# A change to a kernel

A Trainium2 kernel in raw Bass. Each change is traced through the code before it is run; then its result is given, and at the end why.

## The inputs

The reference program's inputs, by name, type and shape:

~~~text
x: float32 [8, 256, 256]
cond_64: float32 [8, 64]
fside_16xSxS_0: float32 [16, 256, 256]
mask_BxS_bk0: bool [8, 256]
L0_cond_wt: float32 [8, 256]
L0_cond_wg: float32 [8, 64]
L0_cond_w_gate: float32 [8, 256, 128]
L0_cond_w_up: float32 [8, 256, 128]
L0_cond_w_down: float32 [8, 128, 256]
L0_cond_sw_gate: float32 [256, 256]
L0_cond_sw_up: float32 [256, 256]
L0_cond_sw_down: float32 [256, 256]
L0_ffn_Wg: float32 [256, 8]
L0_ffn_bg: float32 [8]
L0_ffn_W1: float32 [8, 256, 512]
L0_ffn_b1: float32 [8, 512]
L0_ffn_W2: float32 [8, 512, 256]
L0_ffn_b2: float32 [8, 256]
L1_cond_g_in: float32 [256]
L1_cond_null_attn_bias: float32 [16]
L1_cond_Wq: float32 [256, 1024]
L1_cond_Wkv: float32 [256, 128]
L1_cond_Wo: float32 [1024, 256]
L1_cond_g_out: float32 [256]
L1_ffn_gate_w: float32 [16, 256]
L1_ffn_expert_bias: float32 [16]
L1_ffn_w1: float32 [16, 128, 256]
L1_ffn_b1: float32 [16, 128]
L1_ffn_w2: float32 [16, 256, 128]
L1_ffn_b2: float32 [16, 256]
L1_ffn_w3: float32 [16, 128, 256]
L1_ffn_b3: float32 [16, 128]
L1_ffn_sw1: float32 [256, 256]
L1_ffn_sb1: float32 [256]
L1_ffn_sw2: float32 [256, 256]
L1_ffn_sb2: float32 [256]
L1_ffn_sw3: float32 [256, 256]
L1_ffn_sb3: float32 [256]
~~~

## The kernel

This version passes the check below. Parts that the changes do not touch are left out, as marked.

~~~python
from contextlib import ExitStack
import concourse.bass as bass
from concourse import mybir
F32 = mybir.dt.float32
F16 = mybir.dt.float16
I32 = mybir.dt.int32
U32 = mybir.dt.uint32
U8 = mybir.dt.uint8
ALU = mybir.AluOpType
ACT = mybir.ActivationFunctionType
AX_X = mybir.AxisListType.X
P = 128
BATCH, SEQ, DIM = 8, 256, 256
# ... lines 14 to 19 left out
PAIR = 2
DEEP = 3
ROWS_DEEP = 2 * PAIR * DEEP
HEADS, DH = 16, 64
QT = SEQ // P
KEYS0, KEYS1 = 1 + P, 1 + SEQ
# ... lines 26 to 29 left out
KEYS = KEYS0 + KEYS1
# ... lines 31 to 39 left out
ZROW = DIM + 8
# ... lines 41 to 47 left out
def wait(eng, sem, value):
    if not isinstance(value, int) or value > 0:
        eng.wait_ge(sem, value)
def steps(eng, n, body, lead, lag, first=RING, by=RING):
# ... lines 52 to 60 left out
def one(ap, i):
    return ap[:, bass.ds(i, 1), :].rearrange("p o n -> p (o n)")
# ... lines 63 to 73 left out
        self.before = list(ring.count)
# ... lines 75 to 77 left out
        self.after = list(ring.count)
class Stage:
    def __init__(self, sem, name, experts, src, loads, eps):
        self.name, self.E, self.NT, self.src, self.loads, self.eps = name, experts, slot_tiles(experts), src, loads, eps
# ... lines 82 to 136 left out
class Attention:
    def __init__(self, sem, loads):
# ... lines 139 to 148 left out
        self.bias_ready = sem("c_bias_ready")
# ... lines 150 to 162 left out
        self.bm_ready = sem("c_bm_ready")
# ... lines 164 to 176 left out
def build(nc, io):
    ctx = ExitStack()
    with ctx:
# ... lines 180 to 189 left out
        x2 = sb("x2", [P, TT, DIM])
# ... lines 191 to 203 left out
        c_wq, c_wkv, c_vT, c_wo, c_bias = carve(region_ac, [2048, 256, SEQ, 2048, HEADS * KEYS])
# ... lines 205 to 207 left out
        c_bias = c_bias.rearrange("p (h n) -> p h n", h=HEADS)
        b_w1, b_w2, b_b1, b_b2 = carve(region_bd, [RING * 1024, 8192, 32, 2048])
        b_w1 = b_w1.rearrange("p (r n) -> p r n", r=RING)
        b_w2 = b_w2.rearrange("p (e k n) -> p e k n", e=8, k=4)
        b_b1 = b_b1.rearrange("p (e n) -> p e n", e=8)
        b_b2 = b_b2.rearrange("p (e n) -> p e n", e=8)
        d_w13, d_w2, d_s13, d_s2, d_b13, d_b2, d_sb13, c_kT, _, d_wr = carve(
            region_bd, [8192, 4096, 1024, 512, 32, 4096, 4, KEYS1 + 1, 2 * P, DEEP * PAIR * 2 * KD * P])
        c_x2b = d_w13[:, 6144:8192]
        d_w13 = d_w13.rearrange("p (e k n) -> p e k n", e=16, k=KD)
        d_w2 = d_w2.rearrange("p (e n) -> p e n", e=16)
        d_s13 = d_s13.rearrange("p (k n) -> p k n", k=KD)
        d_s2 = d_s2.rearrange("p (k n) -> p k n", k=2)
        d_b13 = d_b13.rearrange("p (j e) -> p j e", j=2)
        d_stage, d_tmp = carve(d_wr, [2 * 2 * QT * ZROW, 960])
        stage_zero = d_stage[:, 0:ZROW]
        stage_flat = d_stage
        d_stage = d_stage.rearrange("p (r c i n) -> p r c i n", r=2, c=2, i=QT)
        t_raw, t_key, t_tmp, t_oh, t_top, t_den, t_pos, t_dest, t_cmp, t_cnt, t_val, t_row = carve(
            d_tmp, [32, 32, 64, 64, 4, 4, 32, 8, 256, 64, 64, 64])
        t_dest = t_dest.bitcast(U32).rearrange("p (r n) -> p r n", r=2)
        d_wr = d_wr.rearrange("p (r n) -> p r n", r=DEEP * PAIR)
        c_x1, c_x2a = carve(d_b2, [8 * PIECE, 8 * PIECE])
        d_b2 = d_b2.rearrange("p (e n) -> p e n", e=16)
        d_free, d_hT, d_parts = carve(region_ac, [KD * TOKENS, 2 * CHUNKS * QUAD * P, KEPT * 2 * QUAD * P])
        rows, inner, ys, gat = carve(work, [ROWS_DEEP * DIM, 2560, RING * DIM, 2048])
        d_rows = rows[:, 0:ROWS * ZROW].rearrange("p (r n) -> p r n", r=ROWS)
        rows = rows.rearrange("p (r n) -> p r n", r=ROWS_DEEP)
        xr = rows[:, ROWS:ROWS + RING, :]
        sum_rows = rows[:, 0:2 * SUMMED, :].rearrange("p (t c) n -> p t c n", c=2)
        xrT = inner[:, 0:512]
        b_xT, b_hT = carve(inner, [512, 2048])
        xT, hT = carve(inner, [DEEP * PAIR * DIM, RING * PAIR * P])
        logitsT = hT.rearrange("p (r n) -> p r n", r=2)
        xT = xT.rearrange("p (r i k n) -> p r i k n", r=DEEP, i=PAIR, k=KD)
        hT = hT.rearrange("p (r i n) -> p r i n", r=RING, i=PAIR)
        b_xT = b_xT.rearrange("p (r k n) -> p r k n", r=2, k=KD)
        b_hT = b_hT.rearrange("p (r n) -> p r n", r=RING)
        xrT = xrT.rearrange("p (r k n) -> p r k n", r=2, k=KD)
        gat_flat = gat
        rt_a, rt_b = Route(carve, gat), Route(carve, inner[:, 512:2560])
        eq_tile = ys[:, 0:768].bitcast(F16)
        eq_row = work[:, 0:TT * P].bitcast(F16).rearrange("p (k n) -> p k n", k=2 * TT)
        ys = ys.rearrange("p (r n) -> p r n", r=RING)
        d_ys = gat.rearrange("p (r n) -> p r n", r=ROWS)
        gat = gat.rearrange("p (r c n) -> p r c n", r=RING, c=2)
        (c_xn, c_xnT, c_qr, c_bm, c_sc, c_p, c_nullo, c_oT, c_mp, c_small, c_gat, c_v, c_rec) = carve(
            work, [512, 1024, 512, 4 * KEYS, 2 * KEYS, 4 * KEYS, DIM, 3 * SEQ, KEYS, 24, 1024, 2 * QT * DH, 4])
        c_gat = c_gat.rearrange("p (r c n) -> p r c n", r=QT, c=2)
        c_xn = c_xn.rearrange("p (i n) -> p i n", i=QT)
        c_xnT = c_xnT.rearrange("p (o k n) -> p o k n", o=2, k=KD)
        c_qr = c_qr.rearrange("p (r n) -> p r n", r=2)
        c_v = c_v.rearrange("p (r j n) -> p r j n", r=2, j=QT)
        c_x1 = c_x1.rearrange("p (r b n q) -> p r b n q", r=2, b=4, q=32)
        c_x2 = [t.rearrange("p (r a n q) -> p r a n q", r=2, a=4, q=32)[:, r, :, :, :] for t in (c_x2a, c_x2b) for r in range(2)]
        c_bm = c_bm.rearrange("p (r n) -> p r n", r=4)
        c_sc = c_sc.rearrange("p (r n) -> p r n", r=2)
        c_p = c_p.rearrange("p (r o n) -> p r o n", r=2, o=2)
        c_oT = c_oT.rearrange("p (r n) -> p r n", r=3)
# ... lines 267 to 272 stand in the diff
        inv_c = sb("inv_c", [P, 2, 48])
        slot_u = sb("slot_u", [P, 2 * TT], U32)
        home_f = sb("home_f", [P, 48])
        gates = sb("gates", [P, 2, TT])
        len_te = slot_tiles(16) + 1
        tile_tab = sb("tile_tab", [1, 2, len_te], I32)
        tile_expert, tile_start = tile_tab[:, 0, :], tile_tab[:, 1, :]
        d_sel = sb("d_sel", [P, 2, TT])
        id_d = sb("id_d", [P, 2, TT])
        region_of = sb("region_of", [P, 16])
        tile_col = sb("tile_col", [P, 3])
        ramp = sb("ramp", [P, 20])
        d_hot = sb("d_hot", [P, 2, 80], F16)
        ident = sb("ident", [P, P])
        before16 = sb("before16", [P, P], F16)
        ones16 = sb("ones16", [P, P], F16)
        iota_p16 = sb("iota_p16", [P, P], F16)
        iota_t = sb("iota_t", [P, 48])
        iota_128 = sb("iota_128", [P, 48])
        token_id1 = sb("token_id1", [P, 2, TT])
        past_row = sb("past_row", [P, 48])
        rank8 = sb("rank8", [P, 16])
        not_first = sb("not_first", [P, 8, TT])
        ones_f = sb("ones_f", [P, P])
        a_wt = sb("a_wt", [P, KD, 8])
        b_wg = sb("b_wg", [P, KD, 8])
        b_bg = sb("b_bg", [P, 8])
        d_gw = sb("d_gw", [P, KD, 16])
        d_eb = sb("d_eb", [P, 16])
        condT = sb("condT", [64, BATCH])
        a_wgT = sb("a_wgT", [64, 8])
        cg = sb("cg", [64, BATCH, 8])
        lg_g = sb("lg_g", [P, BATCH, 8])
        g_in = sb("g_in", [P, KD])
        d_sb2 = sb("d_sb2", [P, DIM])
        g_out = sb("g_out", [P, DIM])
        nvb = sb("nvb", [P, DH])
        nv2 = sb("nv2", [P, 1])
        nk2 = sb("nk2", [P, 1])
        nullb = sb("nullb", [P, HEADS])
        mask8 = sb("mask8", [P, BATCH, SEQ], U8)
        in_stats = sb("in_stats", [P, QT, 6])
        in_mv = sb("in_mv", [P, QT, 2])
        in_rstd = sb("in_rstd", [P, QT])
        in_shift = sb("in_shift", [P, QT])
        out_stats = sb("out_stats", [P, QT, 6])
        out_mv = sb("out_mv", [P, QT, 2])
        out_rstd = sb("out_rstd", [P, QT])
        out_shift = sb("out_shift", [P, QT])
        minus_half = sb("minus_half", [P, QT])
        psX = ctx.enter_context(nc.psum_tensor("psX", [P, 512], F32))
        psH = ctx.enter_context(nc.psum_tensor("psH", [P, 2, 512], F32))
        psHT = ctx.enter_context(nc.psum_tensor("psHT", [P, 2, 512], F32))
        psS = (psH, psHT)
        route_raw, route_key, route_tmp = (psH[:, 0, a:a + 32] for a in (400, 432, 464))
        psY = ctx.enter_context(nc.psum_tensor("psY", [P, 512], F32))
        psL = ctx.enter_context(nc.psum_tensor("psL", [P, 512], F32))
        psM = ctx.enter_context(nc.psum_tensor("psM", [P, 512], F32))
# ... lines 331 to 348 left out
        def dram_tile(dram, t):
            return by_tile(dram)[bass.ds(t, 1), :, :].rearrange("o p d -> (o p) d")
# ... lines 351 to 375 left out
        def stage(name, experts, src, loads, eps):
            s = Stage(sem, name, experts, src, 16 * loads, eps)
# ... lines 378 to 397 left out
        fB = ffn("bf", B.NT, 512, 4, "gelu", st=B,
                 w_in=lambda j, k, r: b_w1[:, r, (k * 4 + j) * P:(k * 4 + j + 1) * P],
                 w_out=lambda j, e: b_w2[:, bass.ds(e, 1), j, :].rearrange("p o n -> p (o n)"),
                 b_in=lambda e: one(b_b1, e).unsqueeze(2).to_broadcast([P, 4, P]), b_out=lambda e: one(b_b2, e))
        fD = ffn("df", D.NT, 256, 1, "silu", st=D,
                 w_in=lambda j, k, t: d_wr[:, t % (DEEP * PAIR), k * 2 * P + j * P:k * 2 * P + (j + 1) * P],
                 w_out=lambda j, e: one(d_w2, e), b_in=lambda j, e: d_b13[:, j, bass.ds(e, 1)], b_out=lambda e: one(d_b2, e))
# ... lines 405 to 417 left out
        D.shared = shared("ds", D.tokT_ready, QUAD // QT, d_x_of, d_hT, d_parts, d_s13, d_s2, d_sb13)
# ... lines 419 to 422 left out
        fA.w_ring, fA.w_of = a_wr, lambda e: a_gu[:, bass.ds(e, 1), :, :].rearrange("p o k n -> p (o k n)")
        fD.w_ring, fD.w_of = d_wr, lambda e: d_w13[:, bass.ds(e, 1), :, :].rearrange("p o k n -> p (o k n)")
# ... lines 425 to 430 left out
        class Experts:
# ... lines 432 to 434 left out
            def fetch(self, s0, o):
                if live(s0, o, self.f.n):
                    self.eng.reg_load(self.registers[o % self.depth], tile_expert[0:1, bass.ds(s0 + o, 1)])
# ... lines 438 to 756 left out
        def load_broadcast(eng, dst, name, s):
            ap = dst.rearrange("p a n -> p (a n)") if dst.ndim == 3 else dst
# ... lines 759 to 816 left out
        def ask_w1(eng, experts, f, s0, o):
            experts.fetch(s0, o)
            e = experts.of(o)
            eng.dma_start(b_w1[:, o % RING, :], io["b_w1"][bass.ds(e, 1), :, :].rearrange("o p n -> (o p) n")
# ... lines 821 to 868 left out
        def dve_ffn_pairs(dve, f):
# ... lines 870 to 885 left out
            def results(p):
                n, stored = len(f.tiles(p)), f.st.slots_stored
                dve.wait_ge(f.y_mm, p + 1)
                if f.st is D:
                    dst = d_ys[:, PAIR * (p % RING):PAIR * (p % RING) + n, :]
# ... lines 891 to 893 left out
                else:
                    dst = ys[:, PAIR * (p % 2):PAIR * (p % 2) + n, :]
                    if p >= 2:
                        wait_dma(dve, stored, 0, p - 2)
                if f.b_out is None:
                    nc.vector.tensor_copy(dst, pair_y[p % 2][:, 0:n, :]).then_inc(f.y_out, 1)
                else:
                    for t in f.tiles(p):
                        i = t % PAIR
                        last = nc.vector.tensor_tensor(dst[:, i, :], pair_y[p % 2][:, i, :], f.b_out(experts.of(t)), ALU.add)
# ... lines 904 to 965 left out
        def dve_second_choice(dve, st, first):
# ... lines 967 to 973 left out
            v.tensor_tensor(sc, lg, w1[:, part].unsqueeze(2).to_broadcast([P, m, E]), ALU.subtract).then_inc(st.exp_wanted, 1)
        def dve_route(dve, st):
# ... lines 976 to 1013 left out
            done(v.tensor_tensor(base_e, end_e, nt_e, ALU.subtract))
# ... lines 1015 to 1024 left out
            done(v.tensor_tensor(slot_f, slot_f, st.rt.row_f, ALU.subtract))
# ... lines 1026 to 1088 left out
        def pool_gather_rows(pool, st, first, last):
# ... lines 1090 to 1094 left out
            for t in range(first, last):
# ... lines 1096 to 1100 left out
                pool.indirect_dma_start(out=slot_rows(f, t), out_offset=None, in_=st.src,
                                        in_offset=bass.IndirectOffsetOnAxis(ap=inv[:, t:t + 1], axis=0)).then_inc(landed, 16)
        def pool_scatter_rows(pool, st, t):
# ... lines 1104 to 1106 left out
            pool.indirect_dma_start(out=st.pair_dram, out_offset=bass.IndirectOffsetOnAxis(ap=home[:, t:t + 1], axis=0),
                                    in_=ys[:, t % RING, :], in_offset=None).then_inc(st.slots_stored.sems[t % RING], 16)
        def pool_scatter_results(pool, st):
            f = st.ffn
            for t in range(st.NT):
# ... lines 1112 to 1114 left out
                pool.indirect_dma_start(out=st.pair_dram, out_offset=bass.IndirectOffsetOnAxis(ap=home[:, t:t + 1], axis=0),
                                        in_=d_ys[:, t % ROWS, :], in_offset=None).then_inc(st.slots_stored.sems[t % ROWS], 16)
        def sp_load_rows(sp, st):
# ... lines 1118 to 1121 left out
            for t in range(f.n):
# ... lines 1123 to 1128 left out
                sp.dma_start(d_rows[:, t % ROWS, :], d_in[bass.ds(row, P), :]).then_inc(f.loaded.sems[t % ROWS], 16)
# ... lines 1130 to 1154 left out
        def pool_gather_results(pool, st):
            pool.wait_ge(st.routed, st.all_routed)
            wait_dmas(pool, st.slots_stored)
            for t in range(TT):
                if t >= RING:
                    pool.wait_ge(st.combined, t - RING + 1)
                for c in range(2):
                    pool.indirect_dma_start(out=gat[:, t % RING, c, :], out_offset=None, in_=st.slot_dram,
                                            in_offset=bass.IndirectOffsetOnAxis(ap=slot_u[:, c * TT + t:c * TT + t + 1], axis=0)
                                            ).then_inc(st.gathered.sems[t % RING], 16)
        def pair_rows(st, t):
            pairs = st.pair_dram[0:PAIRS, :].rearrange("(c t p) d -> t p c d", c=2, p=P)
            return pairs[bass.ds(t, 1), :, :, :].rearrange("o p c d -> (o p) c d")
# ... lines 1168 to 1178 left out
        C = Attention(sem, 16 * 5)
        first_pair = Use(tokens_stored, 1)
        C.blocks_stored = Use(RingOf((tokens_stored, 0, 2)), NPAIR * BATCH)
        C.blocks_loaded = Use(RingOf((tokens_stored, 2, 4)), NPAIR * BATCH)
# ... lines 1183 to 1196 left out
        def pe_scores(pe, p, j, b):
# ... lines 1198 to 1201 left out
            for i, (a, z) in enumerate(((0, KEYS0), (KEYS0, KEYS))):
# ... lines 1203 to 1323 left out
                    pe_z_counts(pe, b - 2, route_key)
                if j == 7 and last:
                    pe_z_turn(pe, b - 1)
                if j == 5 and not last:
                    pe_kv(pe, b + 1, 1 - odd)
                if j == 7 and not last:
                    pe_v_turn(pe, b + 1)
                over = (j + 3) // NPAIR
                if not (last and over):
                    pe_queries(pe, p + 3, (j + 3) % NPAIR, (odd + over) % 2, b + over)
                if j == 4 and not last:
                    pe_rows(pe, b + 1)
                if s >= 1 and j != 5:
                    pe_out(pe, s - 1, (s - 1) % NPAIR, (s - 1) // NPAIR)
        def batches(eng, batch):
            for b in range(BATCH):
                batch(eng, b, b % 2, b == 0, b == BATCH - 1)
        def pe_attention(pe):
            pe_null(pe)
            pe_keep_clock(pe, 64)
            pe_rows(pe, 0)
            pe_kv(pe, 0, 0)
            pe_queries(pe, 0, 0, 0, 0)
            pe_queries(pe, 1, 1, 0, 0)
            pe_v_turn(pe, 0)
            pe_scores(pe, 0, 0, 0)
            pe_queries(pe, 2, 2, 0, 0)
            batches(pe, pe_batch)
            pairs = NPAIR * BATCH
            for j in range(NPAIR - LAG, NPAIR):
                pe_sum(pe, pairs - NPAIR + j, j, BATCH - 1)
                if j == NPAIR - LAG:
                    pe_z_logits(pe, BATCH - 2, psX)
                pe_out(pe, pairs - NPAIR + j - 1, j - 1, BATCH - 1)
            pe_out(pe, pairs - 1, NPAIR - 1, BATCH - 1)
        def act_rowsT(act, b, odd):
            act.wait_ge(C.xn_turned, b + 1)
            wait(act, C.kv_mm, b - 1)
            for k in range(KD):
                nc.scalar.activation(c_xnT[:, odd, k, :], rows_x[:, k, :, :].rearrange("p i n -> p (i n)"), ACT.Identity,
                                     scale=g_in[:, k:k + 1]).then_inc(C.xnT_ready, 1)
        def act_normal_rows(act, b):
            act.wait_ge(C.in_shifted, b + 1)
            wait(act, C.xn_turned, b)
            for i in range(QT):
                nc.scalar.activation(c_xn[:, i, :], one(x2[:, :, :], 2 * b + i), ACT.Identity, scale=in_rstd[:, i:i + 1],
                                     bias=in_shift[:, i:i + 1]).then_inc(C.xn_ready, 1)
        def act_out(act, b):
            act.wait_ge(C.out_shifted, b + 1)
            for i in range(QT):
                row = one(acc[:, :, :], 2 * b + i)
                nc.scalar.activation(row, row, ACT.Identity, scale=out_rstd[:, i:i + 1], bias=out_shift[:, i:i + 1]).then_inc(C.z_step, 1)
        def act_kv(act, b):
            act.wait_ge(C.kv_mm, b + 1)
            wait(act, C.s_mm, 8 * b)
            for half in (slice(0, DH), slice(DH, P)):
                nc.scalar.copy(c_kT[half, 1:KEYS1].rearrange("p (i b k) -> p i b k", i=QT, b=4),
                               keys_values_x[0:DH, :].rearrange("p (i k b) -> p i b k", i=QT, b=4)).then_inc(C.kvT_ready, 1)
# ... lines 1382 to 1390 stand in the diff
            wait(act, C.s_mm, k - 1)
            nc.scalar.mul(c_qr[:, j % 2, :], psY[:, 0:SEQ], -(float(DH) ** -0.5)).then_inc(C.qr_ready, 1)
        def act_exp(act, p, j, o):
            act.wait_ge(C.score_ready, 2 * p + ORDER.index(o) + 1)
            wait(act, C.blocks_turned, 3 * (p - 2) + ORDER.index(o) + 1)
            for i, (a, z) in enumerate(((0, KEYS0), (KEYS0, KEYS))):
                nc.scalar.activation(c_p[:, j % 2, o, a:z], c_sc[:, o, a:z], ACT.Exp, scale=-1.0,
                                     bias=c_min[:, o, i:i + 1], accum_out=c_sum[:, j % 2, o, i:i + 1]
                                     ).then_inc(C.p_ready, 1)
        def act_load_d(act, p):
            if p < 8:
                act.dma_start(d_w2[:, 2 * p:2 * p + 2, :], io["d_w2"][:, 2 * p:2 * p + 2, :]).then_inc(D.weights_loaded, 16)
            elif p < 12:
                dst, name = ((d_s13, "d_s13"), (d_s2, "d_s2"), (d_sb13, "d_sb13"), (d_b13, "d_b13"))[p - 8]
                act.dma_start(dst, io[name]).then_inc(D.weights_loaded, 16)
        def act_load_pairs(act, b):
            wait(act, B.combined, 2 * b)
            for i in range(QT):
                act.dma_start(c_gat[:, i, :, :], pair_rows(B, 2 * b + i)).then_inc(C.pairs_loaded, 16)
        def act_zT(act, b):
            act.wait_ge(D.tok_turned, b + 1)
            nc.scalar.copy(acc[:, QT * b:QT * b + QT, :].rearrange("p i n -> p (i n)"), psX[:, :]).then_inc(D.tokT_ready, 1)
        def act_dispatch_end(act):
            sh = D.shared
            act_shared_keep(act, sh, 0)
            act_zT(act, BATCH - 1)
            act_shared_keep(act, sh, 1)
            act_shared_keep(act, sh, 2)
            act.wait_ge(D.exp_wanted, 1)
            nc.scalar.activation(d_sel[:, :, :], d_sel[:, :, :], ACT.Sigmoid).then_inc(D.exp_done, 1)
            nc.scalar.activation(in_mv[:, :, 0], in_mv[:, :, 0], ACT.Silu).then_inc(D.exp_done, 1)
            act_shared_keep(act, sh, 3)
        def act_batch(act, b, odd, first, last):
            for j in range(NPAIR):
                p = 8 * b + j
# ... lines 1426 to 1449 stand in the diff
            nc.scalar.activation(a_wgT[:, :], a_wgT[:, :], ACT.Exp)
            act_normal_rows(act, 0)
            act_rowsT(act, 0, 0)
            act_kv(act, 0)
            act_mask(act, 0)
            act_queries(act, 0, 0)
            act_queries(act, 1, 1)
            act_queries(act, 2, 2)
            for o in ORDER:
                act_exp(act, 0, 0, o)
            batches(act, act_batch)
            act_out(act, BATCH - 1)
        def dve_first_batch(dve):
            for i, landed in enumerate((first_pair.sems[0], C.pairs_loaded)):
                row = x2[:, i, :]
                dve.wait_ge(landed, first_pair.after[0] if i == 0 else 16)
                nc.vector.scalar_tensor_tensor(out=row, in0=c_gat[:, i, 0, :], scalar=gates[:, 0, i:i + 1], in1=row,
                                               op0=ALU.mult, op1=ALU.add).then_inc(B.combine_step, 1)
                dve.wait_ge(B.combine_step, i + 1)
                nc.vector.scalar_tensor_tensor(out=row, in0=c_gat[:, i, 1, :], scalar=gates[:, 1, i:i + 1], in1=row,
                                               op0=ALU.mult, op1=ALU.add).then_inc(B.combined, 1)
                dve.wait_ge(B.combined, i + 1)
                nc.vector.bn_stats(in_stats[:, i, :], row).then_inc(C.row_step, 1)
        def dve_row_stats(dve, b):
            for i in range(QT):
                nc.vector.bn_stats(in_stats[:, i, :], one(x2[:, :, :], 2 * b + i)).then_inc(C.row_step, 1)
        def dve_row_moments(dve, b):
            wait(dve, C.in_shifted, b)
            for i in range(QT):
                nc.vector.bn_aggr(in_mv[:, i, :], in_stats[:, i, :]).then_inc(C.row_step, 1)
        def dve_row_variances(dve, b):
            dve.wait_ge(C.row_step, 4 * b + 4)
            wait(dve, C.xn_ready, 2 * b)
            nc.vector.tensor_scalar(in_rstd[:, :], in_mv[:, :, 1:2].rearrange("p i o -> p (i o)"), LN_EPS, None, ALU.add
                                    ).then_inc(C.var_done, 1)
        def dve_v(dve, b):
            dve.wait_ge(C.v_turned, b + 1)
            wait(dve, C.pv_mm, 8 * (b - 1))
            nc.vector.scalar_tensor_tensor(out=c_v[:, b % 2, :, :], in0=values_x, scalar=1.0,
                                           in1=nvb[:, :].unsqueeze(1).to_broadcast([P, QT, DH]), op0=ALU.mult, op1=ALU.subtract
                                           ).then_inc(C.v_ready, 1)
        def dve_scores_wait(dve, p):
            dve.wait_ge(C.s_mm, p + 1)
            dve.wait_ge(C.bm_ready, 2 * p + 2)
        def dve_scores(dve, p, j, o):
            if p > 0:
                dve.wait_ge(C.p_ready, 4 * (p - 1) + 2 * ORDER.index(o) + 2)
            for i, (a, z) in enumerate(((0, KEYS0), (KEYS0, KEYS))):
                last = nc.vector.tensor_tensor_reduce(c_sc[:, o, a:z], psS[j % 2][:, o, a:z], c_bm[:, 2 * (j % 2) + o, a:z], 1.0, -LOWEST,
                                                      ALU.add, ALU.min, c_min[:, o, i:i + 1])
            last.then_inc(C.score_ready, 1)
        def dve_sums(dve, p, j):
            dve.wait_ge(C.p_ready, 4 * p + 4)
            wait(dve, C.blocks_turned, 3 * p)
            nc.vector.reciprocal(c_rec, c_sum[:, j % 2, :, :].rearrange("p o i -> p i o")).then_inc(C.rec_done, 1)
        def dve_recs(dve, p):
            dve.wait_ge(C.rec_done, p + 1)
            for i in range(QT):
# ... lines 1508 to 1614 left out
        def dve_tables(dve):
# ... lines 1616 to 1620 left out
            settling(v.tensor_tensor(c_e, psM[:, 32:48], region_of[:, :], ALU.subtract))
# ... lines 1622 to 1633 left out
            settling(v.tensor_tensor(st, end, nt, ALU.subtract))
# ... lines 1635 to 1648 left out
            v.tensor_copy(tile_tab[0:1, :, 0:48], psL[0:1, 0:96].rearrange("p (j a) -> p j a", j=2)).then_inc(D.routed, 1)
            own, first, keep, dump = home_f[:, :], t_row[:, 0:48], inv_c[:, 0, :], inv_c[:, 1, :]
            settling(v.tensor_scalar(own, psL[:, 48:96], tile_col[:, 0:1], None, ALU.add))
            dve_settled(dve)
            settling(v.tensor_tensor(first, own, psL[:, 96:144], ALU.is_ge))
            settling(v.tensor_tensor(keep, own, psL[:, 144:192], ALU.is_lt))
            dve_settled(dve)
            settling(v.tensor_tensor(keep, keep, first, ALU.mult))
            dve_settled(dve)
            v.scalar_tensor_tensor(out=dump, in0=keep, scalar=0.0, in1=past_row[:, :], op0=ALU.is_equal, op1=ALU.mult
                                   ).then_inc(D.routed, 1)
            dve.wait_ge(D.routed, 2)
        def dve_gates_d(dve):
            v, den = nc.vector, home_f[:, 0:TT]
            dve.wait_ge(D.exp_done, 1)
            settling(v.tensor_tensor(den, d_sel[:, 0, :], d_sel[:, 1, :], ALU.add))
            dve_settled(dve)
            settling(v.tensor_scalar(den, den, D.eps, None, ALU.add))
            dve_settled(dve)
            settling(v.reciprocal(den, den))
            dve_settled(dve)
            settling(v.tensor_tensor(gates[:, :, :], d_sel[:, :, :], den.unsqueeze(1).to_broadcast([P, 2, TT]), ALU.mult))
            dve_settled(dve)
        def dve_dispatch(dve, b, j, last):
            if j == 1 and b >= 3:
                dve_dest(dve, b - 3, route_key)
                dve_counted(dve, b - 3)
            if j == 3 and b >= 2:
                dve_key(dve, b - 2, route_raw, in_psum)
                dve_best(dve, b - 2, 0, in_psum)
            if j == 5 and b >= 2:
                dve_onehot(dve, b - 2, 0, in_psum)
                dve_best(dve, b - 2, 1, in_psum)
            if j == (5 if last else 7) and b >= 2:
                dve_onehot(dve, b - 2, 1, in_psum)
                dve_chosen(dve, b - 2, in_psum)
            if j == 7 and last:
                dve_dest(dve, b - 2, route_key)
                dve_counted(dve, b - 2)
        def dve_batch(dve, b, odd, first, last):
            for j in range(NPAIR):
                p = 8 * b + j
                s = p - LAG
                more = not (last and j == NPAIR - 1)
                dve_blocks(dve, p, j, ORDER[0])
                if j == 0 and not first:
                    dve_v(dve, b)
                if more:
                    dve_scores_wait(dve, p + 1)
                    dve_scores(dve, p + 1, j + 1, ORDER[0])
                if s >= 0:
                    dve_o(dve, s, s % NPAIR)
                dve_blocks(dve, p, j, ORDER[1])
                dve_sums(dve, p, j)
                dve_recs(dve, p)
                if j == 5 and not first:
                    dve_out_raw(dve, b - 1)
# ... lines 1706 to 1712 stand in the diff
                    dve_row_moments(dve, b + 1)
                    dve_row_variances(dve, b + 1)
                if j == 5 and not first:
                    dve.wait_ge(C.out_raw, 2 * b)
                    dve_out_stats(dve, b - 1)
                    dve.wait_ge(C.out_step, 4 * b - 2)
                    dve_out_moments(dve, b - 1)
                    dve_out_variances(dve, b - 1)
        def dve_attention(dve):
            dve.wait_ge(fB.y_out, B.NT)
            for a in (0, KEYS1):
                nc.vector.tensor_copy(c_kT[:, a:a + 1], nk2[:, :]).then_inc(C.kT_fixed, 1)
            dve.wait_ge(C.kT_fixed, 2)
            dve.wait_ge(x_loaded, 16)
            dve_first_batch(dve)
            dve.wait_ge(C.row_step, 2)
            dve_row_moments(dve, 0)
            dve_row_variances(dve, 0)
            settling(nc.vector.tensor_scalar(d_hot[:, 0, 0:16], region_of[:, :], 1.0 / P, None, ALU.mult))
            dve.wait_ge(C.null_mm, 1)
            nc.vector.tensor_copy(c_nullo, psM[:, 0:DIM]).then_inc(C.null_mm, 1)
            dve.wait_ge(C.null_mm, 2)
            dve_v(dve, 0)
            dve_scores_wait(dve, 0)
            for o in ORDER:
                dve_scores(dve, 0, 0, o)
            batches(dve, dve_batch)
            for j in range(NPAIR - LAG, NPAIR):
                dve_o(dve, NPAIR * (BATCH - 1) + j, j)
            dve_key(dve, BATCH - 2, psX, in_sbuf)
            dve_out_raw(dve, BATCH - 1)
            dve.wait_ge(C.out_raw, 2 * BATCH)
            dve_out_stats(dve, BATCH - 1)
            dve.wait_ge(C.out_step, 4 * BATCH - 2)
            dve_out_moments(dve, BATCH - 1)
            dve_out_variances(dve, BATCH - 1)
            for c in range(2):
                dve_best(dve, BATCH - 2, c, in_sbuf)
                dve_onehot(dve, BATCH - 2, c, in_sbuf)
            dve_chosen(dve, BATCH - 2, in_sbuf)
            dve_dest(dve, BATCH - 2, psM)
            dve_counted(dve, BATCH - 2)
            dve_key(dve, BATCH - 1, psL, in_sbuf)
            for c in range(2):
                dve_best(dve, BATCH - 1, c, in_sbuf)
                dve_onehot(dve, BATCH - 1, c, in_sbuf)
            dve_chosen(dve, BATCH - 1, in_sbuf)
            dve_dest(dve, BATCH - 1, psM)
            dve_tables(dve)
            dve_gates_d(dve)
        def pool_bm(pool, b, p, j, o):
# ... lines 1764 to 1770 stand in the diff
            else:
                pool.wait_ge(C.weighted, 4 * b - 4 + h)
            if h > 0 and h % 2 == 0:
                pool.wait_ge(B.combine_step, 2 * b + h // 2)
        def pool_pairs(pool, b, h):
            if h > 0:
                i, c = divmod(h - 1, 2)
                row = one(x2[:, :, :], 2 * b + i)
                pool.tensor_tensor(row, row, c_gat[:, i, c, :], ALU.add).then_inc(B.combined if c else B.combine_step, 1)
            if h < 2 * QT:
                i, c = divmod(h, 2)
                result, gate = c_gat[:, i, c, :], gates[:, c, bass.ds(2 * b + i, 1)]
                pool.tensor_tensor(result, result, gate.to_broadcast([P, DIM]), ALU.mult).then_inc(C.weighted, 1)
        deviations = [0]
        def pool_deviated(pool):
            deviations[0] += 2
            pool.wait_ge(C.rstd_done, deviations[0])
        def pool_row_rstd(pool, b):
            pool.wait_ge(C.var_done, b + 1)
            pool.tensor_tensor(in_rstd[:, :], in_rstd[:, :], minus_half[:, 0:QT], ALU.pow).then_inc(C.rstd_done, 1)
            pool.tensor_scalar(in_shift[:, :], in_mv[:, :, 0:1].rearrange("p i o -> p (i o)"), -1.0, None, ALU.mult).then_inc(C.rstd_done, 1)
            pool_deviated(pool)
            pool.tensor_tensor(in_shift[:, :], in_shift[:, :], in_rstd[:, :], ALU.mult).then_inc(C.in_shifted, 1)
        def pool_add_bias(pool, b):
            for i in range(QT):
                row = one(x2[:, :, :], 2 * b + i)
                pool.tensor_tensor(row, row, d_sb2[:, :], ALU.add).then_inc(C.x_biased, 1)
        def pool_out_rstd(pool, b):
            pool.wait_ge(C.out_var, b + 1)
            pool.tensor_tensor(out_rstd[:, :], out_rstd[:, :], minus_half[:, 0:QT], ALU.pow).then_inc(C.rstd_done, 1)
            pool.tensor_scalar(out_shift[:, :], out_mv[:, :, 0:1].rearrange("p i o -> p (i o)"), -1.0, None, ALU.mult).then_inc(C.rstd_done, 1)
            pool_deviated(pool)
            pool.tensor_tensor(out_shift[:, :], out_shift[:, :], out_rstd[:, :], ALU.mult).then_inc(C.out_shifted, 1)
        def pool_z(pool, b):
            if b == 0:
                pool.wait_ge(D.zeroed, 16)
            if b >= 2:
                for n in range(QT):
                    wait_dma(pool, D.dispatched, 4 * (b - 2), n)
            for i in range(QT):
                pool.tensor_tensor(d_stage[:, b % 2, 0, i, 0:DIM], acc[:, 2 * b + i, :], g_out[:, :], ALU.mult).then_inc(D.token_ready, 1)
        def pool_z_again(pool, b):
            if b >= 2:
                for n in range(QT, 2 * QT):
                    wait_dma(pool, D.dispatched, 4 * (b - 2), n)
            pool.wait_ge(D.token_ready, 4 * b + 2)
            pool.tensor_copy(d_stage[:, b % 2, 1, :, 0:DIM], d_stage[:, b % 2, 0, :, 0:DIM]).then_inc(D.token_ready, 1)
            pool.tensor_copy(d_stage[:, b % 2, :, :, DIM:DIM + 1].rearrange("p c i o -> p c (i o)"), id_d[:, :, 2 * b:2 * b + 2]
                             ).then_inc(D.token_ready, 1)
        def pool_dispatch(pool, b, n):
            if n == 0:
                pool.wait_ge(D.dest_ready, b + 1)
                pool.wait_ge(D.token_ready, 4 * b + 4)
            if n == 0 and b == 0:
                pool.wait_ge(D.zeroed, 16)
            c, i = divmod(n, QT)
            pool.indirect_dma_start(out=d_in, out_offset=bass.IndirectOffsetOnAxis(ap=t_dest[:, b % 2, n:n + 1], axis=0),
                                    in_=d_stage[:, b % 2, c, i, :], in_offset=None).then_inc(D.dispatched.sems[n], 16)
        def pool_batch(pool, b, odd, first, last):
            for j in range(NPAIR):
# ... lines 1831 to 1846 stand in the diff
                    if j in (4, 5) and b >= 3:
                        pool_dispatch(pool, b - 3, 2 * (j - 4) + n)
                    if j == 6 and n == 1 and not first:
                        pool_out_rstd(pool, b - 1)
                    if j == 7 and n == 1 and not first:
                        pool.wait_ge(C.z_step, 2 * b)
                        pool_z(pool, b - 1)
                    if j == 7 and n == 1 and not first:
                        pool_z_again(pool, b - 1)
                    if j == 7 and n == 1 and last:
                        for m in range(2 * QT):
                            pool_dispatch(pool, b - 2, m)
        def pool_biases(pool, t):
            n = t - RING - 20
            if n == 0:
                pool.wait_ge(C.loaded, C.loads)
            if n in (0, 1):
                a = (0, KEYS - 1)[n]
                pool.tensor_copy(c_bias[:, :, a:a + 1].rearrange("p h o -> p (h o)"), nullb[:, :]).then_inc(C.bias_ready, 1)
            elif n in (2, 4):
                a = (1, KEYS0 + P)[(n - 2) // 2]
                own = c_bias[:, :, a:a + P].rearrange("p h (b k) -> p h b k", b=4)
                pool.affine_select(out=own, in_=own, compare_op=ALU.is_ge, fill=-HIDDEN_KEY, base=0,
                                   pattern=[[0, HEADS], [-1, 4], [-4, 32]], channel_multiplier=1).then_inc(C.bias_ready, 1)
# ... lines 1871 to 1879 stand in the diff
                    pool_bm(pool, 0, p, p, o)
            batches(pool, pool_batch)
            pool_out_rstd(pool, BATCH - 1)
            pool.wait_ge(C.z_step, 2 * BATCH)
            pool_z(pool, BATCH - 1)
            pool_z_again(pool, BATCH - 1)
            for b in (BATCH - 2, BATCH - 1):
                for n in range(2 * QT):
                    pool_dispatch(pool, b, n)
        def sp_first_pairs(sp):
            for landed, i in ((first_pair.sems[0], 0), (C.pairs_loaded, 1)):
                sp.dma_start(c_gat[:, i, :, :], pair_rows(B, i)).then_inc(landed, 16)
        def sp_pairs(sp, b):
            wait(sp, B.combined, 2 * b)
            for i in range(QT):
                sp.dma_start(c_gat[:, i, :, :], pair_rows(B, 2 * b + i)).then_inc(C.pairs_loaded, 16)
        def sp_clear_rows(sp):
            sp.wait_ge(C.bias_ready, 5)
            first_rows = d_in.rearrange("(e s) n -> e s n", e=16)[:, 0:P, :].rearrange("e p n -> p e n")
            sp.dma_start(first_rows, stage_zero.unsqueeze(1).to_broadcast([P, 16, ZROW])).then_inc(D.zeroed, 16)
        def sp_store_blocks(sp, p):
            r = p % 4
            sp.wait_ge(C.blocks_turned, 3 * p + 3)
            if p >= 4:
                wait_dma(sp, C.blocks_loaded, 0, p - 4)
            sp.dma_start(blocks_dram[r].rearrange("a (k b) m -> (a k) (b m)", b=4), c_x1[:, p % 2, :, :, :].rearrange("p b n q -> p (b n q)")
                         ).then_inc(C.blocks_stored.sems[p % 2], 16)
        def sp_load_blocks(sp, p):
            r = p % 4
            wait_dma(sp, C.blocks_stored, 0, p)
            wait(sp, C.o_ready, p - 3)
            if p >= 2:
                wait_dma(sp, C.blocks_loaded, 0, p - 2)
            sp.dma_start(c_x2[p % 4].rearrange("p a n q -> p a (n q)"), blocks_dram[r].rearrange("a s m -> s a m")
                         ).then_inc(C.blocks_loaded.sems[p % 2], 16)
        def sp_attention(sp):
            wait_dmas(sp, B.slots_stored)
            sp_first_pairs(sp)
            sp_pairs(sp, 1)
            sp.wait_ge(fB.y_out, B.NT)
            sp_clear_rows(sp)
            sp.dma_start(d_w13[:, 0:12, :, :], io["d_w13"][:, 0:12, :, :]).then_inc(D.weights_loaded, 16)
            pairs = NPAIR * BATCH
            for p in range(pairs):
                sp_store_blocks(sp, p)
                if p >= 1:
                    sp_load_blocks(sp, p - 1)
            sp_load_blocks(sp, pairs - 1)
            sp.wait_ge(C.o_ready, pairs)
            sp.wait_ge(D.weights_loaded, D.loads)
            sp.dma_start(d_w13[:, 12:16, :, :], io["d_w13"][:, 12:16, :, :]).then_inc(D.weights_loaded, 16)
            load_broadcast(sp, d_b2, "d_b2", D.weights_loaded)
        def weighted(st, c, u, t, dst, base):
            return nc.vector.scalar_tensor_tensor(out=dst, in0=gat[:, u, c, :], scalar=gates[:, c, t:t + 1], in1=base,
                                                  op0=ALU.mult, op1=ALU.add)
        block = ctx.enter_context(nc.Block())
        out_stored = Use(tokens_stored, TT)
        first = [(a_wt, "a_wt"), (condT, "condT"), (a_wgT, "a_wgT")]
        small = [(b_wg, "b_wg"), (d_gw, "d_gw"), (g_in, "g_in"),
                 (nv2, "nv2"), (nk2, "nk2")]
        spread = [(b_bg, "b_bg"), (d_eb, "d_eb"), (g_out, "g_out"), (d_sb2, "d_sb2"), (nvb, "nvb"), (nullb, "nullb"), (mask8, "mask")]
        def load_all(eng, pairs, s):
            for dst, name in pairs:
                eng.dma_start(dst[:], io[name]).then_inc(s, 16)
        @block.sync
        def _(sp):
# ... lines 1946 to 1949 left out
            for dst, name in ((a_sgu, "a_sgu"), (a_sdown, "a_sdown"), (a_gu, "a_gu"), (a_down, "a_down")):
                sp.dma_start(dst, io[name]).then_inc(A.weights_loaded, 16)
            load_all(sp, small, consts_loaded)
            for dst, name in spread:
                load_broadcast(sp, dst[:], name, consts_loaded)
# ... lines 1955 to 1964 left out
            for n, (dst, name) in enumerate(((c_wq, "c_wq"), (c_wkv, "c_wkv"), (c_wo, "c_wo"))):
                sp.wait_ge(fB.turned, 2 * RING + 2 * n)
                sp.dma_start(dst, io[name]).then_inc(C.loaded, 16)
            bias = io["fside"].rearrange("h (i p) j -> i p h j", p=P)
            sp.dma_start(c_bias[:, :, 1:KEYS0], bias[0, :, :, 0:P]).then_inc(C.loaded, 16)
            sp.wait_ge(fB.turned, 4 * RING)
            sp.dma_start(c_bias[:, :, KEYS0:KEYS - 1], bias[1]).then_inc(C.loaded, 16)
# ... lines 1972 to 2144 left out
def layout(inputs):
# ... lines 2146 to 2180 left out
    o["mask"] = i["mask_BxS_bk0"].reshape(8, 2, 32, 4).transpose(0, 1, 3, 2).reshape(1, -1)
# ... lines 2182 to 2205 left out
~~~

## The check

Each version is built for the chip and then run in the instruction-level simulator with its race detector on. The run must end, and the outputs must be finite and agree with the reference within bounds. A version can fail by a data race, a semaphore race, a deadlock, NaN or inf, wrong values, a read of memory that it has not written, or a refusal by the build. The simulator fills memory that was never written with NaN and refuses most reads of bytes that still belong to an earlier tile.

## Change 1, to the kernel above

~~~diff
--- before.py
+++ after.py
@@ -267,6 +267,7 @@
         c_min = c_small[:, 0:4].rearrange("p (o i) -> p o i", o=2)
         c_sum = c_small[:, 4:12].rearrange("p (r o i) -> p r o i", r=2, o=2)
         c_rec = c_rec.rearrange("p (i o) -> p i o", i=QT)
+        c_mp = (c_mp, d_tmp[:, 240:240 + KEYS])
         oh16 = sb("oh16", [P, 256], F16)
         inv = sb("inv", [P, 48], U32)
         home = sb("home", [P, 48], U32)
@@ -1382,9 +1383,9 @@
             wait(act, C.v_turned, b)
             nc.scalar.copy(c_vT[DH:P, :], keys_values_x[DH:P, :]).then_inc(C.kvT_ready, 1)
         def act_mask(act, b):
-            wait(act, C.bm_ready, 16 * b)
-            m = mask8[:, bass.ds(b, 1), :].rearrange("p o n -> p (o n)")
-            for dst, src in ((c_mp[:, 1:KEYS0], m[:, 0:P]), (c_mp[:, KEYS0:KEYS - 1], m)):
+            wait(act, C.bm_ready, 16 * (b - 1))
+            m, mask = mask8[:, bass.ds(b, 1), :].rearrange("p o n -> p (o n)"), c_mp[b % 2]
+            for dst, src in ((mask[:, 1:KEYS0], m[:, 0:P]), (mask[:, KEYS0:KEYS - 1], m)):
                 nc.scalar.activation(dst, src, ACT.Copy, scale=-HIDDEN_KEY, bias=HIDDEN_KEY).then_inc(C.mask_ready, 1)
         def act_queries(act, k, j):
             act.wait_ge(C.qr_mm, k + 1)
@@ -1426,24 +1427,25 @@
                 more = not (last and j == NPAIR - 1)
                 if more:
                     act_exp(act, p + 1, j + 1, ORDER[0])
+                if j == 2 and b >= 2:
+                    act_zT(act, b - 2)
                 if not (last and j + 3 >= NPAIR):
                     act_queries(act, p + 3, j + 3)
                 if j == 7 and not first:
                     act_out(act, b - 1)
-                if j == 2 and b >= 2:
-                    act_zT(act, b - 2)
                 if more:
                     act_exp(act, p + 1, j + 1, ORDER[1])
                 if j == 4 and not last:
                     act_rowsT(act, b + 1, 1 - odd)
+                if j == (3 if first else 2) and not last:
+                    act_normal_rows(act, b + 1)
                 if j == 3 and not last:
-                    act_normal_rows(act, b + 1)
+                    act_mask(act, b + 1)
                 act_load_d(act, p)
                 if j == 4 and b + 2 < BATCH:
                     act_load_pairs(act, b + 2)
                 if j == 5 and not last:
                     act_kv(act, b + 1)
-                    act_mask(act, b + 1)
                 if j == 7 and last:
                     act_zT(act, b - 1)
         def act_attention(act):
@@ -1706,7 +1708,7 @@
                 dve_dispatch(dve, b, j, last)
                 if more:
                     dve_scores(dve, p + 1, j + 1, ORDER[1])
-                if j == 2 and not last:
+                if j == (2 if first else 1) and not last:
                     dve.wait_ge(B.combined, 2 * b + 4)
                     dve_row_stats(dve, b + 1)
                     dve.wait_ge(C.row_step, 4 * b + 6)
@@ -1764,7 +1766,7 @@
             if j == 0 and o == ORDER[0]:
                 pool.wait_ge(C.mask_ready, 2 * b + 2)
             wait(pool, C.score_ready, 2 * p + ORDER.index(o) - 3)
-            pool.tensor_tensor(c_bm[:, 2 * (j % 2) + o, :], c_mp, c_bias[:, 2 * j + o, :], ALU.subtract).then_inc(C.bm_ready, 1)
+            pool.tensor_tensor(c_bm[:, 2 * (j % 2) + o, :], c_mp[b % 2], c_bias[:, 2 * j + o, :], ALU.subtract).then_inc(C.bm_ready, 1)
         def pool_pairs_wait(pool, b, h):
             if h == 0:
                 pool.wait_ge(C.pairs_loaded, 32 * b + 16)
@@ -1831,16 +1833,18 @@
                 p = 8 * b + j
                 over = (j + 2) // NPAIR
                 for n, o in enumerate(ORDER):
-                    h = 2 * j + n
-                    if h <= 2 * QT and not last:
-                        pool_pairs_wait(pool, b + 1, h)
+                    early = j >= 6 and b + 2 < BATCH
+                    h = 2 * j + n - 12 if early else 2 * j + n if first else 2 * j + n + 2
+                    due = early or (h <= 2 * QT and not last)
+                    if due:
+                        pool_pairs_wait(pool, b + 2 if early else b + 1, h)
                     if j == 4 and n == 0:
                         pool.wait_ge(C.xn_ready, 2 * b + 2)
                     if not (last and over):
                         pool_bm(pool, b + over, p + 2, (j + 2) % NPAIR, o)
-                    if h <= 2 * QT and not last:
-                        pool_pairs(pool, b + 1, h)
-                    if j == 3 and n == 0 and not last:
+                    if due:
+                        pool_pairs(pool, b + 2 if early else b + 1, h)
+                    if (j, n) == ((3, 0) if first else (2, 1)) and not last:
                         pool_row_rstd(pool, b + 1)
                     if j == 4 and n == 0:
                         pool_add_bias(pool, b)
@@ -1871,9 +1875,10 @@
             elif n == 6:
                 pool.memset(stage_flat, 0.0).then_inc(C.bias_ready, 1)
         def pool_attention(pool):
-            for a in (0, KEYS - 1):
-                pool.memset(c_mp[:, a:a + 1], 0.0).then_inc(C.bias_ready, 1)
-            pool.wait_ge(C.bias_ready, 7)
+            for mask in c_mp:
+                for a in (0, KEYS - 1):
+                    pool.memset(mask[:, a:a + 1], 0.0).then_inc(C.bias_ready, 1)
+            pool.wait_ge(C.bias_ready, 9)
             pool_row_rstd(pool, 0)
             for p in range(2):
                 for o in ORDER:
~~~

### Trace

1. The hunks in order.
 - c_mp becomes a pair; the second mask lies in d_tmp columns 240 up to 240+KEYS.
 - act_mask waits `bm_ready` for 16*(b-1) and writes `c_mp[b % 2]`.
 - act_batch: act_zT goes ahead of act_queries at j==2; act_normal_rows goes to j==2 (3 in the first batch); act_mask goes from j==5 to j==3.
 - dve_batch: row statistics go to j==1 (2 in the first batch).
 - pool_bm reads `c_mp[b % 2]`.
 - pool_batch: new h, `early` and `due`; pool_row_rstd at (2,1), or (3,0) in the first batch.
 - pool_attention: four memsets and a wait for 9 on bias_ready.

2. Second mask: what lies under it? KEYS0=129 and KEYS1=257, so KEYS=386 and the range is 240 to 626 of 960. The d_tmp carve runs t_raw 0, t_key 32, t_tmp 64, t_oh 128, t_top 192, t_den 196, t_pos 200, t_dest 232, t_cmp 240, t_cnt 496, t_val 560, t_row 624. The mask covers t_cmp, t_cnt, t_val and two columns of t_row. t_dest, which the scatters read, ends at 240 and is clear. In dve_tables t_row is written after the last batch; by then DVE has waited `C.bm_ready, 2 * p + 2` for p=63, so all mask reads are done. The bodies of dve_dest and its neighbours are left out, so use of t_cmp inside a batch cannot be judged. In region_bd the mask starts at 18470+2112+240=20822. gat of 2048 = RING*2*256 gives RING=4, so the b_ carve ends at 14368, below it.

3. Who writes all 386 columns? act_mask fills 1 to 129 and 129 to 385; the memsets fill 0 and 385 of both masks. bias_ready receives five increments in pool_biases (n = 0, 1, 2, 4, 6) and four here, which makes 9. It closes.

4. Can act_mask overwrite a mask in use? For b=2 it waits for 16, which is all of batch 0's pool_bm, the last reader of mask 0. For b=1 there is no wait and no earlier reader. For b=7 it waits for 96, all of batches 0 to 5. pool_bm still waits `C.mask_ready, 2 * b + 2`. Closed on both sides.

5. Can the earlier act_zT block? Only act_queries(p+3) now stands behind it. Where pe_z_turn sits for middle batches is left out. PE needs query p+3 of j=2 for scores only about two trips later; the exp of ORDER[1] stood behind act_zT before and still does. No printed line makes a cycle.

6. pool_batch in the first batch, b=0: `h = ... 2 * j + n if first` gives h=0 to 4 at j=0n0 to j=2n0 for batch 1. In pool_pairs, trip h adds result h-1 and scales result h; B.combined rises at h=2 and h=4. After dve_first_batch (2), batch 1 brings combined to 4, combine_step to 4 and weighted to 4. DVE in the first batch waits 2*0+4=4 at j=2. Correct.

7. Early trips of b=0, j=6 and 7, for batch 2: `2 * j + n - 12` gives 12-12=0, 13-12=1, 14-12=2, 15-12=3. Are the loads there? act_load_pairs(2) at ACT's j==4 brings pairs_loaded to 48+32=80=32*2+16, which h=0 waits for. Afterwards weighted is 8, combine_step 6 (h=1, h=3), combined 5 (h=2).

8. Next batch, b=1, not first: does h continue at 4? `2 * j + n + 2` at j=0, n=0 is 2, at n=1 is 3, at j=1, n=0 is 4. All meet `h <= 2 * QT`, that is h<=4, and the target is again b+1=2. Trips 2 and 3 are therefore executed twice for batch 2. The waits do not stop it: weighted 4*2-4+2=6 is met by 8, combine_step 4+1=5 is met by 6.

9. Effect on values. The repeated h=2 adds c_gat[:,0,1] to x2 row 4 a second time and scales c_gat[:,1,0] by its gate a second time. The repeated h=3 adds that again to row 5 and scales c_gat[:,1,1] twice; h=4 then adds a doubly gated value. Batches 2 to 7 all carry this, the last through b=5's early trips and b=6.

10. Effect on the counts. The repeated h=2 raises combined from 5 to 6. DVE at b=1, j=1 has `dve.wait_ge(B.combined, 2 * b + 4)`, also 6. That value now means "row 4 added again", not "row 5 finished". Pool has yet to execute the repeated h=3 add to row 5 (j=0, n=1) and the h=4 add (j=1, n=0), while dve_row_stats(2) runs bn_stats over rows 4 and 5.

11. Does another wait order them? DVE's last wait on Pool before this is dve_scores_wait(10), bm_ready 22, reached by pool_bm(p=10, ORDER[1]) at Pool's j=0, n=1. The h=3 add is issued after that pool_bm, and the h=4 add after pool_bm(11). The p_ready and s_mm waits in printed DVE lines depend on ACT and PE; dve_dispatch at j=1 acts only for b>=3. The engines run their own streams and meet only at semaphores, as the Trainium skill's architecture page states. So Pool's write of x2 row 5 and DVE's bn_stats read of it are unordered.

12. Do later batches recover? combined gains 3 per batch from batch 2 on against a threshold step of 2, so the waits only become looser; act_load_pairs(3), which waits for 6, is loosened as well. Counts exceed their targets, so no hang follows. The increments come from Pool alone after the first batch, in its own order, so this is not a wait met by rival engines.

13. Moved statistics otherwise: row_rstd at (2,1) follows h=4 at (1,0) and DVE's j=1; act_normal_rows at j=2 waits in_shifted b+2. `C.xn_ready, 2 * b` in dve_row_variances and `C.in_shifted, b` in dve_row_moments still protect in_rstd and in_mv. No cycle appears.

14. Weighing: the duplicated trips make the results wrong on every schedule, but that shows only at the final comparison. The count they disturb also leaves x2 row 5 written by Pool and read by DVE with nothing between them at b=1, which a race detector can report. The forecast is a data race, with wrong values as the next candidate.

Verdict before the run: it fails with a data race (chance of passing: 3 in 100).

### Result

The version failed with a data race.

~~~text
RaceCondition: Single-core race (core 0)
READ(x2) without proper synchronization with prior op WRITE(x2) which is Pool instruction #224, but this READ is only synchronized with Pool instructions through #222.
Prior Instruction I-4749 :  PL TensorTensor out=[dt.float32@x2_set+1280:[[4096, 128], [1, 256]]] in=[dt.float32@x2_set+1280:[[4096, 128], [1, 256]], dt.float32@work_set+7854:[[8752, 128], [1, 256]]] op=AluOpType.add  update:S[b_combine_step]++1
[cut]
~~~

## Trying a fix

Step 8 found the repeated trips behind it. The unordered WRITE, Pool #224, is the early h=3 add: `x2_set+1280` is row 5, `work_set+7854` is `c_gat[:, 1, 0, :]`, and it increments `b_combine_step`. After early h=0 to 3, the ordinary trips must start at h=4, hence offset 4.

~~~diff
--- before.py
+++ after.py
@@ -1835,5 +1835,5 @@
                 for n, o in enumerate(ORDER):
                     early = j >= 6 and b + 2 < BATCH
-                    h = 2 * j + n - 12 if early else 2 * j + n if first else 2 * j + n + 2
+                    h = 2 * j + n - 12 if early else 2 * j + n if first else 2 * j + n + 4
                     due = early or (h <= 2 * QT and not last)
                     if due:
~~~

Every batch from 2 on now gets h=0 to 3 early and h=4 once, at j=0, n=0. At b=1 `combined` goes from 5 to 6 only with the last add to row 5, so `dve_row_stats` is ordered after it, and gates apply once. The remaining risk is a hidden fault: mask 1 lies over `t_cmp`, `t_cnt` and `t_val`, whose uses inside batches are left out. That weighs moderately. Chance of passing: 80 in 100.

The patched version passed the check.

The run confirms that the patched version passes the check; it was not run on a chip. The patch cures the fault: h=0 to 3 run early and h=4 follows at j=0, n=0, so no trip repeats. It adds no wait and takes back no moved hunk. Early trips from j=7 alone, with 14 subtracted, would by the code fit the old offset 2. No run tested the other hunks alone.

## Why change 1 failed

In the passing kernel each trip of a batch ran once; here the repeated h=3 add reads row 5 after a wait for `weighted` 7, which the early h=2 trip meets before the early h=3 add writes the row.

The rule is the message's: a read must be synchronized with the prior write. A count orders that write only if it cannot be reached before the write is done. A chip would be harmed: by the code, results are added and gated twice on any schedule, and the Trainium skill's architecture page calls unsynced concurrent access a real hazard (not run).

The trace in hindsight. The forecast of a data race was right, and step 8's repeated trips decided it; the reported pair is Pool's own two h=3 adds, not the pair of steps 10 and 11. Step 2 left the use of `t_cmp` inside a batch open, and step 5 rested on left-out PE lines with "about two trips later"; the patched version passes with both of those edits, which settles them for this check.

To carry over. When a change moves part of an unrolled sequence into an earlier loop trip, list the index values of both parts and check that each occurs exactly once. A repeated trip also raises its semaphore again, so a later threshold can be met before the work it stood for.
